# A change to a kernel

A Trainium2 kernel in Tile. Each change is traced through the code before it is run; then its result is given, and at the end why.

## The inputs

From the reference program:

~~~python
kernel_name = 'mk_gnn_preln_d1_gnn_r8_e85c33'
_drawn_inputs = setup_inputs
def setup_inputs(seed: int=0):
    np.random.seed(seed)
    _w = jnp.asarray
    def _rec_inputs():
        import jax
        import jax.numpy as jnp
        _gk = jax.random.key(seed)
        x = -6.415e-05 + 1 * jax.random.normal(jax.random.fold_in(_gk, 1), (1250, 1024), jnp.float32)
        src = jax.random.randint(jax.random.fold_in(_gk, 2), (20000,), 0, 1250, jnp.int32)
        dst = jax.random.randint(jax.random.fold_in(_gk, 3), (20000,), 0, 1250, jnp.int32)
        _o = jnp.argsort(dst, stable=True)
        src = src[_o]
        dst = dst[_o]
        edge_type_8 = jax.random.randint(jax.random.fold_in(_gk, 12), (20000,), 0, 8, jnp.int32)
        return (x, src, dst, edge_type_8)
    x, src, dst, edge_type_8 = _rec_inputs()
    def _L0_gnn_setup():
        import jax, jax.numpy as jnp
        import numpy as np
        N, D, R, E = (1250, 1024, 8, 10000)
        def _rgcn(x, edge_index, edge_type, weight, root, bias):
            src, dst = (edge_index[0], edge_index[1])
            msgs = x[src]
            out = x @ root + bias
            n = x.shape[0]
            for r in range(weight.shape[0]):
                mask = (edge_type == r).astype(x.dtype)
                sums = jax.ops.segment_sum(msgs * mask[:, None], dst, num_segments=n)
                cnt = jax.ops.segment_sum(mask, dst, num_segments=n)
                mean = sums / jnp.maximum(cnt, 1.0)[:, None]
                out = out + mean @ weight[r]
            return out
        key = jax.random.key(seed)
        ks = jax.random.split(key, 8)
        s = 1.0 / np.sqrt(D)
        x = jax.random.normal(ks[0], (N, D), dtype=jnp.float32)
        edge_index = jax.random.randint(ks[1], (2, E), 0, N, dtype=jnp.int64)
        edge_type = jax.random.randint(ks[2], (E,), 0, R, dtype=jnp.int64)
        weight = jax.random.normal(ks[3], (R, D, D), dtype=jnp.float32) * s
        root = jax.random.normal(ks[4], (D, D), dtype=jnp.float32) * s
        bias = jnp.zeros((D,), dtype=jnp.float32)
        w_gate = jax.random.normal(ks[5], (2 * D, D), dtype=jnp.float32) * (1.0 / np.sqrt(2 * D))
        b_gate = jnp.zeros((D,), dtype=jnp.float32)
        return {'x': x, 'edge_index': edge_index, 'edge_type': edge_type, 'weight': weight, 'root': root, 'bias': bias, 'w_gate': w_gate, 'b_gate': b_gate}
    _L0_gnn_all = _L0_gnn_setup()
    _L0_gnn_in = {k: v for k, v in _L0_gnn_all.items() if k in ('weight', 'root', 'bias', 'w_gate', 'b_gate')}
    del _L0_gnn_all
    return {'x': x, 'src': src, 'dst': dst, 'edge_type_8': edge_type_8, 'L0_gnn_weight': _L0_gnn_in['weight'], 'L0_gnn_root': _L0_gnn_in['root'], 'L0_gnn_bias': _L0_gnn_in['bias'], 'L0_gnn_w_gate': _L0_gnn_in['w_gate'], 'L0_gnn_b_gate': _L0_gnn_in['b_gate']}
def setup_inputs(seed=0):
    import zlib
    import numpy as np
    out = dict(_drawn_inputs(seed))
    spreads = {'L0_gnn_bias': (0.0, 0.1), 'L0_gnn_b_gate': (0.0, 0.1)}
    factors = {}
    for name, (base, spread) in spreads.items():
        noise = np.random.default_rng([zlib.crc32(name.encode()), seed]).standard_normal(out[name].shape)
        drawn = base * np.exp(spread * noise) if base else spread * noise
        out[name] = jnp.asarray(drawn.astype(out[name].dtype))
    for name, factor in factors.items():
        out[name] = (out[name] * factor).astype(out[name].dtype)
    return out
~~~

## The kernel

This version passes the check below.

~~~python
from contextlib import ExitStack
from itertools import zip_longest
import concourse.bass as bass
import concourse.tile as tile
from concourse import mybir
from concourse.masks import make_identity
from concourse._compat import with_exitstack
F32 = mybir.dt.float32
BF16 = mybir.dt.bfloat16
I32 = mybir.dt.int32
AF = mybir.ActivationFunctionType
OP = mybir.AluOpType
AX = mybir.AxisListType
EPS = 1e-5
@with_exitstack
def tile_rgcn_highway(
    ctx: ExitStack,
    tc: tile.TileContext,
    x: bass.AP,
    src: bass.AP,
    dst: bass.AP,
    etype: bass.AP,
    weight: bass.AP,
    root: bass.AP,
    bias: bass.AP,
    w_gate: bass.AP,
    b_gate: bass.AP,
    out: bass.AP,
):
    nc = tc.nc
    P = 128
    N, D = x.shape
    R = weight.shape[0]
    E = src.shape[0]
    KC = D // P
    KQ = KC // 2
    Q = D // 2
    ND = -(-N // P)
    NP = ND // 2
    NCH = -(-E // P)
    EL = E - (NCH - 1) * P
    G = 3
    R0 = (0, 3, 6, R)
    K = ((20, 10, 8, 7, 7, 6, 5, 5, 4, 3), (20, 10, 8, 7, 7, 6, 5, 5, 4, 3),
         (16, 7, 6, 5, 4, 4, 3, 3, 2, 2))
    SLOTS = max(max(k) for k in K)
    WIDE = SLOTS + R
    MORE = 4
    KEYS = ND * P
    NHI = G * ND
    NTB = R * ND
    FAR = 1 << 20
    CG = 4
    A11, A12, A22, S1, S2, S3, S4 = range(7)
    A21 = S3
    def nrows(d):
        return min(P, N - d * P)
    def block(d):
        return slice(d * P, d * P + nrows(d))
    def nedges(c):
        return P if c < NCH - 1 else EL
    const = ctx.enter_context(tc.tile_pool(name="const", bufs=1))
    keep = ctx.enter_context(tc.tile_pool(name="keep", bufs=1))
    wpool = ctx.enter_context(tc.tile_pool(name="wpool", bufs=1))
    rows = ctx.enter_context(tc.tile_pool(name="rows", bufs=4))
    dram = ctx.enter_context(tc.tile_pool(name="dram", bufs=1, space=bass.MemoryType.DRAM))
    psum = ctx.enter_context(tc.tile_pool(name="psum", bufs=1, space=bass.MemoryType.PSUM))
    h_dram = dram.tile([N, D], F32, name="h_dram")
    u_dram = dram.tile([N, D], F32, name="u_dram")
    hr_dram = dram.tile([N, D], F32, name="hr_dram")
    z_dram = dram.tile([N, D], F32, name="z_dram")
    keys_dram = dram.tile([NCH * P], I32, name="keys_dram")
    los_dram = dram.tile([NCH * P], I32, name="los_dram")
    y = [dram.tile([(R0[g + 1] - R0[g]) * N, D], F32, name=f"y{g}") for g in range(G)]
    table = dram.tile([G * KEYS * WIDE, 1], I32, name="table")
    table_more = dram.tile([G * KEYS * MORE, 1], I32, name="table_more")
    val_dram = dram.tile([G, KEYS], F32, name="val_dram")
    node_dram = [dram.tile([KEYS, 1], I32, name=f"node_dram{g}") for g in range(G)]
    def bank():
        return psum.tile([P, 512], F32, name="ps", bufs=6)
    wbuf = [wpool.tile([P, KQ, Q], F32, name=f"w{i}") for i in range(9)]
    class Factors:
        def __init__(self, w, old=None):
            self.w, self.old = w, old
        def load(self, i, j, to):
            queue = nc.scalar if self.old else nc.sync
            queue.dma_start(to, self.w[i * Q:(i + 1) * Q, j * Q:(j + 1) * Q]
                            .rearrange("(k p) n -> p k n", p=P))
            return to
        def load_first(self):
            old = self.old
            if old is None:
                free = wbuf
                self.place = dict(b11=free[0], t3=free[1], b22=free[2], t1=free[3], t2=free[4],
                                  b21=free[5], t4=free[6])
                self.spare = free[7:]
            else:
                p = old.place
                self.place = dict(b11=old.spare[0], t3=old.spare[1], b22=p["b11"], t1=p["t1"],
                                  t2=p["t2"], b21=p["b22"], t4=p["t3"])
                self.spare = [p["b21"], p["t4"]]
            p = self.place
            self.of = {A11: p["b11"], A12: p["b21"], S4: p["b22"], S1: p["t1"], S2: p["t2"],
                       S3: p["t3"], A22: p["t4"]}
            self.load(0, 0, p["b11"])
            self.load(0, 1, p["t3"])
        def load_b22(self):
            self.load(1, 1, self.place["b22"])
        def load_b21(self):
            self.load(1, 0, self.place["b21"])
        def make_t1(self):
            p = self.place
            nc.vector.tensor_sub(p["t1"], p["t3"], p["b11"])
        def make_t2_t3(self):
            p = self.place
            nc.vector.tensor_sub(p["t2"], p["b22"], p["t1"])
            nc.vector.tensor_sub(p["t3"], p["b22"], p["t3"])
        def make_t4(self):
            p = self.place
            nc.vector.tensor_sub(p["t4"], p["b21"], p["t2"])
    def transposed(aop, part, of, n):
        for half, to in enumerate(((A11, A12), (A21, A22))[part]):
            p = bank().rearrange("p (k f) -> p k f", k=KQ)
            for i in range(KQ):
                k = KQ * half + i
                nc.tensor.transpose(p[:, i, :n], of[:n, k * P:(k + 1) * P], ident[:n, :n])
            copy = nc.vector.tensor_copy if half else nc.scalar.copy
            copy(aop[:, to, :, :n], p[:, :, :n])
            if n < P:
                nc.gpsimd.memset(aop[:, to, :, n:], 0.0)
    def left(aop):
        nc.vector.tensor_add(aop[:, S1], aop[:, A21], aop[:, A22])
        nc.vector.tensor_sub(aop[:, S2], aop[:, S1], aop[:, A11])
        nc.vector.tensor_sub(aop[:, S3], aop[:, A11], aop[:, A21])
        nc.vector.tensor_sub(aop[:, S4], aop[:, A12], aop[:, S2])
    def product(aop, w, to, between=lambda j: None):
        c11, c12 = to[0][:, :Q], to[0][:, Q:]
        c21, c22 = to[1][:, :Q], to[1][:, Q:]
        step = [0]
        def add(b, i, fresh=False):
            for k in range(KQ):
                nc.tensor.matmul(b, aop[:, i, k, :], w.of[i][:, k, :], start=(fresh and k == 0),
                                 stop=(k == KQ - 1), skip_group_check=True)
        def done():
            between(step[0])
            step[0] += 1
        b, c = bank(), bank()
        add(b, A11, True)
        nc.scalar.copy(c11, b)
        done()
        add(c, S1, True)
        nc.scalar.copy(c22, c)
        done()
        add(b, S2)
        nc.scalar.copy(c12, b)
        done()
        add(c, S4)
        nc.vector.tensor_add(c12, c12, c)
        done()
        add(b, S3)
        d = rows.tile([P, Q], F32, name="part", bufs=2)
        nc.scalar.copy(d, b)
        nc.vector.tensor_add(c22, c22, d)
        done()
        a = bank()
        add(a, A12, True)
        nc.vector.tensor_add(c11, c11, a)
        done()
        add(b, A22)
        nc.scalar.copy(c21, b)
        done()
    mats = [weight[0], root] + [weight[r] for r in range(1, R)] + [w_gate[D:, :], w_gate[:D, :]]
    ROOT = 1
    NM = len(mats)
    fac = []
    for w in mats:
        fac.append(Factors(w, fac[-1] if fac else None))
    def step(s, i, between=lambda j: None):
        def beside(j):
            new = fac[s + 1]
            if i == 0 and j == 2 and s > 0:
                fac[s].make_t4()
            if i == 0 and j == 3:
                new.load_first()
            if i == NP - 1:
                if j == 0:
                    new.load_b22()
                elif j == 1:
                    new.make_t1()
                elif j == 3:
                    new.load_b21()
                elif j == 5:
                    new.make_t2_t3()
            between(j)
        t = [rows.tile([P, D], F32, name="row") for _ in range(2)]
        product(h_op[i], fac[s], t, between=beside)
        for part in range(2):
            d = i + part * NP
            n = nrows(d)
            at = slice(d * P, d * P + n)
            if s == NM - 2:
                to = z_dram[at, :]
            elif s == ROOT:
                to = hr_dram[at, :]
            else:
                r = s - (s > ROOT)
                g = max(k for k in range(G) if R0[k] <= r)
                o = (r - R0[g]) * N + d * P
                to = y[g][o:o + n, :]
            nc.sync.dma_start(to, t[part][:n])
    steps = iter([(s, i) for s in range(NM - 1) for i in range(NP)])
    ident = const.tile([P, P], F32, name="ident")
    make_identity(nc, ident)
    eps = const.tile([P, 1], F32, name="eps")
    nc.gpsimd.memset(eps, EPS)
    key_col = const.tile([P, NCH], F32, name="key_col")
    row_col = const.tile([P, NCH], I32, name="row_col")
    rank = const.tile([P, NCH], F32, name="rank")
    node = const.tile([P, G, ND], I32, name="node")
    node_key = const.tile([P, G, ND], I32, name="node_key")
    idx = const.tile([P, G, ND, WIDE], I32, name="idx")
    rcp = idx.bitcast(F32)[:, :, :, SLOTS:]
    w_of = const.tile([P, G, ND, SLOTS], F32, name="w_of")
    most = const.tile([P, 2], F32, name="most")
    n_pass = const.tile([1, 1], I32, name="n_pass")
    h_op = [keep.tile([P, 7, KQ, P], F32, name=f"h_op{i}") for i in range(NP)]
    def rows_of(to, of, at):
        nc.gpsimd.indirect_dma_start(
            out=to, out_offset=None, in_=of,
            in_offset=bass.IndirectOffsetOnAxis(ap=at, axis=0))
    def to_rows(of, frm, at, group):
        ins = nc.gpsimd.indirect_dma_start(
            out=of, out_offset=bass.IndirectOffsetOnAxis(ap=at, axis=0), in_=frm, in_offset=None)
        tc.declare_no_dep(ins.ins, group=group, reason="rows differ")
        tc.add_to_no_dep_group(group, ins.ins)
    def slot_rows(g, of, to):
        for d in range(ND):
            rows_of(to[:, d, :], of, node_key[:, g, d:d + 1])
    def slot_weights(g, at, w, t, drc):
        n = at.shape[2]
        for r in range(R0[g], R0[g + 1]):
            by, to = rcp[:, g, :, r], w
            if r > R0[g]:
                by, to = drc, t
                nc.vector.tensor_sub(drc, rcp[:, g, :, r], rcp[:, g, :, r - 1])
            nc.vector.scalar_tensor_tensor(to, at, float((r - R0[g]) * N),
                                           by[:, :, None].to_broadcast([P, ND, n]),
                                           op0=OP.is_ge, op1=OP.mult)
            if r > R0[g]:
                nc.vector.tensor_add(w, w, t)
        nc.vector.scalar_tensor_tensor(w, at, float(FAR), w, op0=OP.is_lt, op1=OP.mult)
    table_rows = table.rearrange("(k s) o -> k (s o)", s=WIDE)
    more_rows = table_more.rearrange("(k s) o -> k (s o)", s=MORE)
    with ExitStack() as early:
        ix1 = early.enter_context(tc.tile_pool(name="ix1", bufs=1))
        first_part = early.enter_context(ExitStack())
        xpool = first_part.enter_context(tc.tile_pool(name="xpool", bufs=3))
        def load_x(i):
            ts = []
            for part in range(2):
                d = i + part * NP
                n = nrows(d)
                t = xpool.tile([P, D], F32, name="xt")
                nc.sync.dma_start(t[:n], x[d * P:d * P + n, :])
                ts.append(t)
            return ts
        def normed(i, ts):
            for part in range(2):
                d = i + part * NP
                n = nrows(d)
                xt = ts[part]
                st = xpool.tile([P, 2, 6], F32, name="st")
                for j in range(2):
                    nc.vector.bn_stats(st[:n, j, :], xt[:n, j * Q:(j + 1) * Q])
                mv = xpool.tile([P, 2], F32, name="mv")
                nc.vector.bn_aggr(mv[:n], st[:n].rearrange("p a b -> p (a b)"))
                sd = xpool.tile([P, 1], F32, name="sd")
                nc.scalar.activation(sd[:n], mv[:n, 1:2], AF.Sqrt, bias=eps[:n])
                rs = xpool.tile([P, 1], F32, name="rs")
                nc.vector.reciprocal(rs[:n], sd[:n])
                less = xpool.tile([P, 1], F32, name="less")
                nc.vector.scalar_tensor_tensor(less[:n], mv[:n, 0:1], -1.0, rs[:n],
                                               op0=OP.mult, op1=OP.mult)
                nc.scalar.activation(xt[:n], xt[:n], AF.Relu, scale=rs[:n], bias=less[:n])
                nc.sync.dma_start(h_dram[d * P:d * P + n, :], xt[:n])
        def factored(i, ts):
            for part in range(2):
                transposed(h_op[i], part, ts[part], nrows(i + part * NP))
            left(h_op[i])
        xs = {0: load_x(0)}
        fac[0].load_first()
        fac[0].load_b22()
        fac[0].load_b21()
        xs[1] = load_x(1)
        normed(0, xs[0])
        factored(0, xs[0])
        fac[0].make_t1()
        fac[0].make_t2_t3()
        fac[0].make_t4()
        tb_col = ix1.tile([P, NCH], F32, name="tb_col")
        less_lo = ix1.tile([P, NCH], F32, name="less_lo")
        hi_col = ix1.tile([P, NCH], F32, name="hi_col")
        first = ix1.tile([P, NCH], F32, name="first")
        io = ix1.tile([P, P], F32, name="io")
        pid = ix1.tile([P, 1], F32, name="pid")
        less_pid = ix1.tile([P, 1], F32, name="less_pid")
        before = ix1.tile([P, P], F32, name="before")
        runs = ix1.tile([P, NHI + NTB], F32, name="runs")
        def columns():
            with tc.tile_pool(name="ix0", bufs=1) as ix0:
                far = ix0.tile([P, G * ND * WIDE // 4], I32, name="far")
                nc.gpsimd.memset(far, FAR)
                for t in table.rearrange("(a p f) o -> a p (f o)", a=4, p=P):
                    nc.sync.dma_start(t, far)
                C2 = NCH - P
                ed, f = {}, {}
                for name, of, pad in (("dst", dst, G * KEYS), ("typ", etype, R), ("src", src, 0)):
                    t = ix0.tile([P, 2, P], I32, name=f"e_{name}")
                    nc.gpsimd.memset(t[:, 1, :], pad)
                    nc.sync.dma_start(t[:, 0, :], of[:P * P].rearrange("(c p) -> c p", p=P))
                    nc.sync.dma_start(t[:C2 - 1, 1, :],
                                        of[P * P:(NCH - 1) * P].rearrange("(c p) -> c p", p=P))
                    nc.sync.dma_start(t[C2 - 1:C2, 1, :EL], of[None, (NCH - 1) * P:])
                    ed[name] = t
                yield
                for name in ("dst", "typ", "src"):
                    f[name] = ix0.tile([P, 2, P], F32, name=f"f_{name}")
                    nc.vector.tensor_copy(f[name], ed[name])
                late = ix0.tile([P, 2, P], F32, name="late")
                nc.vector.tensor_single_scalar(late, f["typ"], float(R0[1]), op=OP.is_ge)
                for g in range(2, G):
                    nc.vector.scalar_tensor_tensor(late, f["typ"], float(R0[g]), late,
                                                   op0=OP.is_ge, op1=OP.add)
                key = ix0.tile([P, 2, P], F32, name="key")
                nc.vector.scalar_tensor_tensor(key, late, float(KEYS), f["dst"],
                                               op0=OP.mult, op1=OP.add)
                key_i = ix0.tile([P, 2, P], I32, name="key_i")
                nc.vector.tensor_copy(key_i, key)
                lo_i = ix0.tile([P, 2, P], I32, name="lo_i")
                nc.vector.tensor_single_scalar(lo_i, key_i, P - 1, op=OP.bitwise_and)
                for to, of in ((keys_dram, key_i), (los_dram, lo_i)):
                    nc.sync.dma_start(to[:P * P].rearrange("(c p) -> c p", p=P), of[:, 0, :])
                    nc.sync.dma_start(to[P * P:].rearrange("(c p) -> c p", p=P), of[:C2, 1, :])
                yield
                blk_i = ix0.tile([P, 2, P], I32, name="blk_i")
                nc.vector.tensor_single_scalar(blk_i, ed["dst"], 7, op=OP.arith_shift_right)
                blk = ix0.tile([P, 2, P], F32, name="blk")
                nc.vector.tensor_copy(blk, blk_i)
                row = ix0.tile([P, 2, P], F32, name="row")
                nc.vector.scalar_tensor_tensor(row, f["typ"], float(N), f["src"],
                                               op0=OP.mult, op1=OP.add)
                for g in range(1, G):
                    less = late
                    nc.vector.tensor_scalar(less, f["typ"], float(R0[g]),
                                            float((R0[g - 1] - R0[g]) * N),
                                            op0=OP.is_ge, op1=OP.mult)
                    nc.vector.tensor_add(row, row, less)
                tb = ix0.tile([P, 2, P], F32, name="tb")
                nc.vector.scalar_tensor_tensor(tb, f["typ"], float(ND), blk,
                                               op0=OP.mult, op1=OP.add)
                yield
                for of, to in ((key, key_col), (row, row_col), (tb, tb_col)):
                    p = bank()
                    nc.tensor.transpose(p[:, :P], of[:, 0, :], ident)
                    nc.tensor.transpose(p[:, P:P + C2], of[:C2, 1, :], ident[:C2, :C2])
                    nc.vector.tensor_copy(to, p[:, :NCH])
                yield
                kcol_i = ix0.tile([P, NCH], I32, name="kcol_i")
                nc.vector.tensor_copy(kcol_i, key_col)
                part_i = ix0.tile([P, NCH], I32, name="part_i")
                nc.vector.tensor_single_scalar(part_i, kcol_i, P - 1, op=OP.bitwise_and)
                nc.vector.tensor_single_scalar(less_lo, part_i, -1.0, op=OP.mult)
                nc.vector.tensor_single_scalar(part_i, kcol_i, 7, op=OP.arith_shift_right)
                nc.vector.tensor_copy(hi_col, part_i)
                nc.vector.tensor_single_scalar(first, key_col, float(WIDE), op=OP.mult)
                nc.gpsimd.iota(io, pattern=[[1, P]], base=0, channel_multiplier=0,
                               allow_small_or_imprecise_dtypes=True)
                nc.gpsimd.iota(pid, pattern=[[0, 1]], base=0, channel_multiplier=1,
                               allow_small_or_imprecise_dtypes=True)
                nc.vector.tensor_scalar(before, io, pid, None, op0=OP.is_lt)
                nc.vector.tensor_single_scalar(less_pid, pid, -1.0, op=OP.mult)
                yield
        def slots(ix):
            now = {}
            seen = {-1: ix.tile([P, CG, NHI + NTB], F32, name="seen", bufs=3)}
            nc.vector.memset(seen[-1][:, CG - 1, :], 0.0)
            ng = -(-NCH // CG)
            def chunks(j):
                return range(j * CG, min(j * CG + CG, NCH))
            def one_hots(j):
                c0, c1 = j * CG, chunks(j)[-1] + 1
                m = c1 - c0
                is_lo = ix.tile([P, CG, P], BF16, name="is_lo")
                for i in range(m):
                    nc.scalar.activation(is_lo[:, i, :], io, AF.Abs,
                                         bias=less_lo[:, c0 + i:c0 + i + 1])
                nc.scalar.activation(is_lo[:, :m, :], is_lo[:, :m, :], AF.Relu, scale=-1.0,
                                     bias=1.0)
                is_at = ix.tile([P, CG, NHI + NTB], BF16, name="is_at", bufs=4)
                for t, of, width in ((is_at[:, :, :NHI], hi_col, NHI),
                                     (is_at[:, :, NHI:], tb_col, NTB)):
                    nc.vector.tensor_tensor(t[:, :m, :],
                                            of[:, c0:c1, None].to_broadcast([P, m, width]),
                                            io[:, None, :width].to_broadcast([P, m, width]),
                                            op=OP.is_equal)
                now[j] = dict(is_lo=is_lo, is_at=is_at)
            def count(j):
                cs, o = chunks(j), now[j]
                m = len(cs)
                p = psum.tile([P, CG, P], F32, name="ps_n", bufs=1)[:, :, :NHI + NTB]
                for i in range(m):
                    nc.tensor.matmul(p[:, i, :], o["is_lo"][:, i, :], o["is_at"][:, i, :],
                                     start=True, stop=True)
                seen[j] = ix.tile([P, CG, NHI + NTB], F32, name="seen", bufs=3)
                for i in range(m):
                    was = seen[j][:, i - 1, :] if i else seen[j - 1][:, CG - 1, :]
                    nc.vector.tensor_add(seen[j][:, i, :], was, p[:, i, :])
                if j == ng - 1:
                    nc.vector.tensor_copy(runs, seen[j][:, m - 1, :])
            def load_keys(j):
                c0, m = j * CG, len(chunks(j))
                for name, of in (("k_bc", keys_dram), ("l_bc", los_dram)):
                    t = now[j][name] = ix.tile([P, CG, P], I32, name=name, bufs=3)
                    nc.sync.dma_start(t[:, :m, :].rearrange("p c e -> p (c e)"),
                                      of[None, c0 * P:(c0 + m) * P].to_broadcast([P, m * P]))
            def as_int(j):
                m = len(chunks(j))
                s_i = now[j]["s_i"] = ix.tile([P, CG, NHI], I32, name="s_i")
                nc.scalar.copy(s_i[:, 0, :], seen[j - 1][:, CG - 1, :NHI])
                if m > 1:
                    nc.scalar.copy(s_i[:, 1:m, :], seen[j][:, :m - 1, :NHI])
            def split(j):
                m, o = len(chunks(j)), now[j]
                s_2 = o["s_2"] = ix.tile([P, CG, 2, NHI], I32, name="s_2")
                for a, mask in enumerate((-P, P - 1)):
                    nc.vector.tensor_single_scalar(s_2[:, :m, a, :], o["s_i"][:, :m, :], mask,
                                                   op=OP.bitwise_and)
            def as_bf16(j):
                m, o = len(chunks(j)), now[j]
                s_b = o["s_b"] = ix.tile([P, CG, 2, NHI], BF16, name="s_b")
                nc.scalar.copy(s_b[:, :m], o["s_2"][:, :m])
            def to_los(j):
                m, o = len(chunks(j)), now[j]
                to_lo = o["to_lo"] = ix.tile([P, CG, P], BF16, name="to_lo")
                nc.scalar.activation(to_lo[:, :m, :], o["l_bc"][:, :m, :], AF.Abs, bias=less_pid)
                nc.scalar.activation(to_lo[:, :m, :], to_lo[:, :m, :], AF.Relu, scale=-1.0,
                                     bias=1.0)
            def place(j):
                cs, o = chunks(j), now.pop(j)
                m, c0 = len(cs), cs[0]
                c1 = c0 + m
                p = psum.tile([P, 512], F32, name="ps_q", bufs=1)
                for i in range(m):
                    nc.tensor.matmul(p[:, i * 2 * NHI:(i + 1) * 2 * NHI], o["to_lo"][:, i, :],
                                     o["s_b"][:, i].rearrange("p a b -> p (a b)"),
                                     start=True, stop=True)
                q = p[:, :CG * 2 * NHI].rearrange("p (c a b) -> p c a b", a=2, b=NHI)
                own = ix.tile([P, CG, 2, NHI], F32, name="own", bufs=1)
                nc.vector.tensor_tensor(
                    own[:, :m], q[:, :m],
                    o["is_at"][:, :m, None, :NHI].to_broadcast([P, m, 2, NHI]), op=OP.mult)
                o2 = ix.tile([P, CG], F32, name="o2")
                nc.vector.reduce_sum(o2[:, :m], own[:, :m].rearrange("p c a b -> p c (a b)"),
                                     axis=AX.X)
                for i, c in enumerate(cs):
                    junk = ix.tile([P, P], F32, name="junk", bufs=1)
                    nc.vector.scalar_tensor_tensor(junk, o["k_bc"][:, i, :], key_col[:, c:c + 1],
                                                   before, op0=OP.is_equal, op1=OP.mult,
                                                   accum_out=rank[:, c:c + 1])
                nc.vector.tensor_add(rank[:, c0:c1], rank[:, c0:c1], o2[:, :m])
                over = ix.tile([P, CG], F32, name="over")
                nc.vector.tensor_single_scalar(over[:, :m], rank[:, c0:c1], float(SLOTS),
                                               op=OP.is_ge)
                at = ix.tile([P, CG], F32, name="at")
                nc.vector.tensor_add(at[:, :m], first[:, c0:c1], rank[:, c0:c1])
                at_i = ix.tile([P, CG], I32, name="at_i")
                nc.vector.scalar_tensor_tensor(at_i[:, :m], over[:, :m], float(FAR), at[:, :m],
                                               op0=OP.mult, op1=OP.add)
                for i, c in enumerate(cs):
                    n = nedges(c)
                    ins = nc.gpsimd.indirect_dma_start(
                        out=table[:, :],
                        out_offset=bass.IndirectOffsetOnAxis(ap=at_i[:n, i:i + 1], axis=0),
                        in_=row_col[:n, c:c + 1], in_offset=None,
                        bounds_check=G * KEYS * WIDE - 1, oob_is_err=False)
                    tc.declare_no_dep(ins.ins, group="scatter", reason="each edge has its own slot")
                    tc.add_to_no_dep_group("scatter", ins.ins)
            for j in range(ng + 3):
                for f, of in ((one_hots, j), (load_keys, j - 1), (as_int, j - 2), (to_los, j - 3),
                              (None, None), (count, j - 1), (split, j - 2),
                              (None, None), (as_bf16, j - 2), (place, j - 3)):
                    if f is None:
                        yield
                    elif 0 <= of < ng:
                        f(of)
        def order():
            with tc.tile_pool(name="sort", bufs=1) as sp:
                ids = sp.tile([P, ND], I32, name="ids")
                nc.gpsimd.iota(ids, pattern=[[P, ND]], base=0, channel_multiplier=1)
                ids_f = sp.tile([P, ND], F32, name="ids_f")
                nc.vector.tensor_copy(ids_f, ids)
                val = sp.tile([P, NHI], F32, name="val")
                nc.vector.tensor_scalar(val, runs[:, :NHI], 63.0, 2048.0, op0=OP.min, op1=OP.mult)
                val3 = val.rearrange("p (g d) -> p g d", g=G)
                nc.vector.tensor_sub(val3, val3, ids_f[:, None, :].to_broadcast([P, G, ND]))
                nc.sync.dma_start(val_dram.rearrange("g (p d) -> p g d", p=P), val3)
                v_bc = sp.tile([P, G, KEYS], F32, name="v_bc")
                nc.sync.dma_start(v_bc.rearrange("p g k -> p (g k)"),
                                  val_dram.rearrange("(o g) k -> o (g k)", o=1)
                                  .to_broadcast([P, G * KEYS]))
                rc = sp.tile([P, ND, R], F32, name="rc")
                nc.vector.tensor_scalar_max(rc.rearrange("p d r -> p r d"),
                                            runs[:, NHI:].rearrange("p (r d) -> p r d", r=R), 1.0)
                nc.vector.reciprocal(rc, rc)
                for g in range(G):
                    nc.sync.dma_start(
                        table[g * KEYS * WIDE:(g + 1) * KEYS * WIDE]
                        .rearrange("(d p s) o -> p d (s o)", p=P, s=WIDE)[:, :, SLOTS:],
                        rc.bitcast(I32))
                one = sp.tile([P, 1], F32, name="one")
                nc.vector.memset(one, 1.0)
                yield
                yield
                pos = sp.tile([P, NHI], F32, name="pos")
                pos_i = sp.tile([P, G, ND], I32, name="pos_i")
                def places(g):
                    for d in range(ND):
                        c = g * ND + d
                        junk = sp.tile([P, KEYS], BF16, name="junk")
                        nc.vector.scalar_tensor_tensor(
                            junk, v_bc[:, g, :], val[:, c:c + 1], one.to_broadcast([P, KEYS]),
                            op0=OP.is_gt, op1=OP.mult, accum_out=pos[:, c:c + 1])
                        if d % 3 == 2:
                            yield
                    nc.vector.tensor_copy(pos_i[:, g, :], pos[:, g * ND:(g + 1) * ND])
                    for d in range(ND):
                        ins = nc.gpsimd.indirect_dma_start(
                            out=node_dram[g][:, :],
                            out_offset=bass.IndirectOffsetOnAxis(ap=pos_i[:, g, d:d + 1], axis=0),
                            in_=ids[:, d:d + 1], in_offset=None,
                            bounds_check=KEYS - 1, oob_is_err=False)
                        tc.declare_no_dep(ins.ins, group="nodes", reason="places differ")
                        tc.add_to_no_dep_group("nodes", ins.ins)
                    yield
                drc = sp.tile([P, ND], F32, name="drc")
                t = sp.tile([P, ND, SLOTS], F32, name="t")
                def load_nodes(g):
                    nc.sync.dma_start(node[:, g, :],
                                      node_dram[g].rearrange("(d p) o -> p (d o)", p=P))
                    yield
                    yield
                    nc.gpsimd.tensor_single_scalar(node_key[:, g, :], node[:, g, :], g * KEYS,
                                                   op=OP.add)
                    slot_rows(g, table_rows, idx[:, g])
                def weights(g):
                    slot_weights(g, idx[:, g, :, :SLOTS], w_of[:, g], t, drc)
                for g in range(G):
                    yield from places(g)
                    if g > 0:
                        yield from load_nodes(g - 1)
                    if g > 1:
                        weights(g - 2)
                yield
                yield
                yield from load_nodes(G - 1)
                weights(G - 2)
                for _ in range(6):
                    yield
                weights(G - 1)
                nc.vector.reduce_max(most[:, 0:1], runs[:, :NHI], axis=AX.X)
                far_k = sp.tile([P, NHI], F32, name="far_k")
                nc.vector.memset(far_k, 0.0)
                for g in range(G):
                    for d in range(ND):
                        if K[g][d] < SLOTS:
                            nc.vector.reduce_max(far_k[:, g * ND + d:g * ND + d + 1],
                                                 w_of[:, g, d, K[g][d]:], axis=AX.X)
                nc.vector.reduce_max(most[:, 1:2], far_k, axis=AX.X)
                yield
        def norms():
            for i in range(1, NP):
                if i + 1 < NP:
                    xs[i + 1] = load_x(i + 1)
                yield
                normed(i, xs[i])
                yield
                yield
                factored(i, xs[i])
            first_part.close()
        def index():
            for _ in zip_longest(columns(), norms()):
                yield
            with tc.tile_pool(name="ix", bufs=2) as ix:
                yield from slots(ix)
            yield from order()
        todo = index()
        going = [True]
        def on(j):
            if going[0]:
                going[0] = next(todo, 0) is None
        while going[0]:
            step(*next(steps), on)
    with ExitStack() as edges_part:
        gpool = edges_part.enter_context(tc.tile_pool(name="gpool", bufs=4))
        upool = edges_part.enter_context(tc.tile_pool(name="upool", bufs=4))
        bias_bc = edges_part.enter_context(tc.tile_pool(name="bpool", bufs=1)).tile(
            [P, D], F32, name="bias_bc")
        nc.sync.dma_start(bias_bc, bias[None, :].to_broadcast([P, D]))
        fresh = [4]
        def got():
            t = gpool.tile([P, D], F32, name="got")
            if fresh[0]:
                nc.gpsimd.memset(t, 0.0)
                fresh[0] -= 1
            return t
        def add_slot(u, g, d, k, at, w):
            n = nrows(d)
            t = got()
            nc.gpsimd.indirect_dma_start(
                out=t[:n], out_offset=None, in_=y[g][:, :],
                in_offset=bass.IndirectOffsetOnAxis(ap=at[:n, d, k:k + 1], axis=0),
                bounds_check=y[g].shape[0] - 1, oob_is_err=False)
            nc.vector.scalar_tensor_tensor(u[:n], t[:n], w[:n, d, k:k + 1], u[:n],
                                           op0=OP.mult, op1=OP.add)
        us = {}
        def u_rows(g, d):
            n = nrows(d)
            u = upool.tile([P, D], F32, name="u")
            rows_of(u[:n], (u_dram if g else hr_dram)[:, :], node[:n, g, d:d + 1])
            return u
        def edges(g, blocks):
            ahead = u_rows(g, blocks[0])
            for d in blocks:
                n = nrows(d)
                u = ahead
                if g == 0:
                    nc.vector.tensor_add(u[:n], u[:n], bias_bc[:n])
                for k in range(K[g][d]):
                    if k == min(2, K[g][d] - 1) and d < blocks[-1]:
                        ahead = u_rows(g, d + 1)
                    add_slot(u, g, d, k, idx[:, g], w_of[:, g])
                    yield
                if g < G - 1:
                    to_rows(u_dram[:, :], u[:n], node[:n, g, d:d + 1], f"u{g}")
                else:
                    us[d] = u
        def spread(e, total, parts):
            said = [0, 0]
            def between(j):
                said[0] += 1
                while said[1] < min(total, -(-total * said[0] // parts)):
                    next(e, None)
                    said[1] += 1
                if said[0] == parts:
                    for _ in e:
                        pass
            return between
        def passes_needed():
            p = bank()
            nc.tensor.transpose(p[:1, :P], most[:, 0:1], ident)
            nc.tensor.transpose(p[:1, P:2 * P], most[:, 1:2], ident)
            top = const.tile([1, 2], F32, name="top")
            nc.vector.reduce_max(top, p[:1, :2 * P].rearrange("o (a b) -> o a b", a=2), axis=AX.X)
            nc.vector.tensor_scalar(top[:, 0:1], top[:, 0:1], float(MORE - 1 - SLOTS), 0.0,
                                    op0=OP.add, op1=OP.max)
            nc.vector.tensor_single_scalar(top[:, 1:2], top[:, 1:2], 0.0, op=OP.is_gt)
            top_i = const.tile([1, 2], I32, name="top_i")
            nc.vector.tensor_copy(top_i, top)
            nc.vector.tensor_single_scalar(top_i[:, 0:1], top_i[:, 0:1], 2,
                                           op=OP.arith_shift_right)
            nc.vector.tensor_max(n_pass, top_i[:, 0:1], top_i[:, 1:2])
        s, i = next(steps)
        while s <= R0[1]:
            step(s, i)
            s, i = next(steps)
        for g in range(G - 1):
            last = R0[g + 2]
            if g == G - 2:
                passes_needed()
            pairs_left = sum(k < NP - 1 for k in range(i, NP)) + (last - s) * (NP - 1)
            beside = spread(edges(g, range(ND)), sum(K[g]), 7 * pairs_left)
            while s <= last:
                step(s, i, beside if i < NP - 1 else lambda j: None)
                s, i = next(steps)
        passes = nc.values_load(n_pass[0:1, 0:1], min_val=0, max_val=E // MORE,
                                skip_runtime_bounds_check_because="no more passes than edges")
        with tc.If(passes > 0):
            def further(g, d, ks, at, w):
                n = nrows(d)
                u = upool.tile([P, D], F32, name="u")
                rows_of(u[:n], u_dram[:, :], node[:n, g, d:d + 1])
                for k in ks:
                    add_slot(u, g, d, k, at, w)
                nc.gpsimd.indirect_dma_start(
                    out=u_dram[:, :],
                    out_offset=bass.IndirectOffsetOnAxis(ap=node[:n, g, d:d + 1], axis=0),
                    in_=u[:n], in_offset=None)
            for g in range(G):
                for d in range(ND):
                    if K[g][d] < SLOTS:
                        further(g, d, range(K[g][d], SLOTS), idx[:, g], w_of[:, g])
            scratch = got()
            used = [0]
            def part_of(n):
                used[0] += n
                return scratch[:, used[0] - n:used[0]]
            done = rank
            nc.vector.tensor_single_scalar(done, rank, float(-SLOTS), op=OP.add)
            far_more = part_of(G * ND * MORE).bitcast(I32)
            nc.gpsimd.memset(far_more, FAR)
            under, where, where_i = part_of(NCH), part_of(NCH), part_of(NCH).bitcast(I32)
            at_more = part_of(ND * MORE).bitcast(I32).rearrange("p (d k) -> p d k", k=MORE)
            w_more, t_more = [part_of(ND * MORE).rearrange("p (d k) -> p d k", k=MORE)
                              for _ in range(2)]
            drc = part_of(ND)
            with tc.For_i(0, passes, 1):
                nc.gpsimd.dma_start(table_more.rearrange("(p f) o -> p (f o)", p=P), far_more)
                nc.vector.tensor_single_scalar(under, done, 0.0, op=OP.is_lt)
                nc.vector.tensor_single_scalar(where, done, float(MORE), op=OP.is_ge)
                nc.vector.tensor_add(under, under, where)
                nc.vector.scalar_tensor_tensor(where, key_col, float(MORE), done,
                                               op0=OP.mult, op1=OP.add)
                nc.vector.scalar_tensor_tensor(where, under, float(FAR), where,
                                               op0=OP.mult, op1=OP.add)
                nc.vector.tensor_scalar_max(where_i, where, 0.0)
                for c in range(NCH):
                    n = nedges(c)
                    nc.gpsimd.indirect_dma_start(
                        out=table_more[:, :],
                        out_offset=bass.IndirectOffsetOnAxis(ap=where_i[:n, c:c + 1], axis=0),
                        in_=row_col[:n, c:c + 1], in_offset=None,
                        bounds_check=G * KEYS * MORE - 1, oob_is_err=False)
                for g in range(G):
                    slot_rows(g, more_rows, at_more)
                    slot_weights(g, at_more, w_more, t_more, drc)
                    for d in range(ND):
                        further(g, d, range(MORE), at_more, w_more)
                nc.vector.tensor_single_scalar(done, done, float(-MORE), op=OP.add)
        LG = G - 1
        def place_of(what, i, part):
            o = ("z", "d").index(what)
            if i % 2 == 0:
                w = fac[NM - 1].spare[o].rearrange("p k n -> p (k n)")
                return w[:, part * D:(part + 1) * D]
            return h_op[2 + o][:, 2 * part:2 * part + 2].rearrange("p a k f -> p (a k f)")
        def bgate_half(j):
            return h_op[2 + j][:, 6].rearrange("p k f -> p (k f)")
        def ready(i):
            aop = h_op[i % 2]
            for part in range(2):
                d = 2 * i + part
                transposed(aop, part, us[d], nrows(d))
            left(aop)
        def ready_rows(i):
            for part in range(2):
                d = 2 * i + part
                n = nrows(d)
                at = node[:n, LG, d:d + 1]
                zt, dt = place_of("z", i, part), place_of("d", i, part)
                ht, xt = got(), got()
                rows_of(zt[:n], z_dram[:, :], at)
                rows_of(ht[:n], h_dram[:, :], at)
                rows_of(xt[:n], x, at)
                nc.scalar.activation(dt[:n], us.pop(d)[:n], AF.Tanh)
                for j in range(2):
                    half = zt[:n, j * Q:(j + 1) * Q]
                    nc.vector.tensor_add(half, half, bgate_half(j)[:n])
                nc.vector.tensor_sub(dt[:n], dt[:n], ht[:n])
                nc.vector.tensor_mul(zt[:n], zt[:n], dt[:n])
                nc.vector.tensor_add(zt[:n], zt[:n], ht[:n])
                nc.vector.tensor_add(zt[:n], zt[:n], xt[:n])
        def pair_edges(i):
            if i >= NP:
                return iter(()), 0
            return edges(LG, (2 * i, 2 * i + 1)), K[LG][2 * i] + K[LG][2 * i + 1]
        between = [spread(*pair_edges(0), 7 * (NP - 2)), spread(*pair_edges(1), 7 * 2)]
        for _ in range(NP):
            def beside(j):
                between[i >= NP - 2](j)
                if i == NP - 1 and j == 3:
                    ready(0)
            step(s, i, beside)
            s, i = next(steps, (None, None))
        for j in range(2):
            nc.sync.dma_start(bgate_half(j), b_gate[None, j * Q:(j + 1) * Q].to_broadcast([P, Q]))
        ready_rows(0)
        for i in range(NP):
            e = spread(*pair_edges(i + 2), 3)
            def beside(j):
                if i == 0 and j == 2:
                    fac[NM - 1].make_t4()
                if j < 3:
                    e(j)
                elif j == 3 and i + 1 < NP:
                    ready(i + 1)
                    ready_rows(i + 1)
            t = [rows.tile([P, D], F32, name="row") for _ in range(2)]
            product(h_op[i % 2], fac[NM - 1], t, between=beside)
            for part in range(2):
                d = 2 * i + part
                n = nrows(d)
                zt, dt = place_of("z", i, part), place_of("d", i, part)
                for j in (1, 0):
                    at = slice(j * Q, (j + 1) * Q)
                    nc.vector.tensor_mul(t[part][:n, at], t[part][:n, at], dt[:n, at])
                    nc.vector.tensor_add(t[part][:n, at], t[part][:n, at], zt[:n, at])
                to_rows(out, t[part][:n], node[:n, LG, d:d + 1], "out")
_INS = ["x", "src", "dst", "edge_type_8", "L0_gnn_weight", "L0_gnn_root", "L0_gnn_bias",
        "L0_gnn_w_gate", "L0_gnn_b_gate"]
def kernel(**inputs):
    import numpy as _np
    import concourse.bacc as _bacc
    from concourse.bass_utils import run_bass_kernel_spmd as _run
    nc = _bacc.Bacc("TRN2", target_bir_lowering=False, num_devices=1)
    arrays, args = {}, []
    for name in _INS:
        a = _np.ascontiguousarray(inputs[name])
        arrays[f"in_{name}_dram"] = a
        args.append(nc.dram_tensor(f"in_{name}_dram", a.shape, mybir.dt.from_np(a.dtype),
                                   kind="ExternalInput").ap())
    args.append(nc.dram_tensor("out_0_dram", inputs["x"].shape, F32, kind="ExternalOutput").ap())
    with tile.TileContext(nc) as tc:
        tile_rgcn_highway(tc, *args)
    r = _run(nc, [arrays], core_ids=[0])
    return r.results[0]["out_0_dram"]
~~~

## The check

Each version is built for the chip and then run in the instruction-level simulator with its race detector on. The run must end, and the outputs must be finite and agree with the reference within bounds. A version can fail by a data race, a semaphore race, a deadlock, NaN or inf, wrong values, a read of memory that it has not written, or a refusal by the build. The simulator fills memory that was never written with NaN and refuses most reads of bytes that still belong to an earlier tile. Tile gives a tile its slot at its first write; tiles of one tag take their slots in the order in which the code first writes them, while other ready work may be reordered; a deadlock over slots is found when the kernel is built.

## Change 1, to the kernel above

~~~diff
--- before.py
+++ after.py
@@ -28,6 +28,8 @@
     out: bass.AP,
 ):
     nc = tc.nc
+    E_ = mybir.EngineType
+    ctx.enter_context(tc.manual_schedule(engines={E_.PE, E_.DVE, E_.Activation, E_.SP}))
     P = 128
     N, D = x.shape
     R = weight.shape[0]
@@ -255,15 +257,12 @@
         ix1 = early.enter_context(tc.tile_pool(name="ix1", bufs=1))
         first_part = early.enter_context(ExitStack())
         xpool = first_part.enter_context(tc.tile_pool(name="xpool", bufs=3))
-        def load_x(i):
-            ts = []
-            for part in range(2):
-                d = i + part * NP
-                n = nrows(d)
-                t = xpool.tile([P, D], F32, name="xt")
-                nc.sync.dma_start(t[:n], x[d * P:d * P + n, :])
-                ts.append(t)
-            return ts
+        def load_x(i, part):
+            d = i + part * NP
+            n = nrows(d)
+            t = xpool.tile([P, D], F32, name="xt")
+            nc.sync.dma_start(t[:n], x[d * P:d * P + n, :])
+            return t
         def normed(i, ts):
             for part in range(2):
                 d = i + part * NP
@@ -287,13 +286,14 @@
             for part in range(2):
                 transposed(h_op[i], part, ts[part], nrows(i + part * NP))
             left(h_op[i])
-        xs = {0: load_x(0)}
+        xs = {0: [load_x(0, 0), load_x(0, 1)]}
         fac[0].load_first()
         fac[0].load_b22()
         fac[0].load_b21()
-        xs[1] = load_x(1)
+        xs[1] = [load_x(1, 0)]
         normed(0, xs[0])
         factored(0, xs[0])
+        xs[1].append(load_x(1, 1))
         fac[0].make_t1()
         fac[0].make_t2_t3()
         fac[0].make_t4()
@@ -580,12 +580,14 @@
         def norms():
             for i in range(1, NP):
                 if i + 1 < NP:
-                    xs[i + 1] = load_x(i + 1)
+                    xs[i + 1] = [load_x(i + 1, 0)]
                 yield
                 normed(i, xs[i])
                 yield
                 yield
                 factored(i, xs[i])
+                if i + 1 < NP:
+                    xs[i + 1].append(load_x(i + 1, 1))
             first_part.close()
         def index():
             for _ in zip_longest(columns(), norms()):
~~~

### Trace

1. The diff, in order.
 - Hunk 1 adds `E_` and enters `tc.manual_schedule(engines={E_.PE, E_.DVE, E_.Activation, E_.SP})` on `ctx`, before every pool. By its name it keeps the written order on four queues; Pool is not listed. No buffer changes.
 - Hunk 2 makes `load_x(i, part)` load one `xt` tile (tag `xt`, `bufs=3`) and return it.
 - Hunk 3 loads (0,0), (0,1), then the weights, then (1,0); (1,1) comes after `factored(0, xs[0])`.
 - Hunk 4 does the same in `norms()`: part 0 at the head of trip i, part 1 after `factored(i, xs[i])`.

2. Operands and indices of the new `load_x`. With N=1250, ND=10, NP=5, part 1 of i=4 is block 9, with 1250-1152=98 rows. `t[:n]` and the x slice both have n rows. The DMA lines are as before.

3. Does `xs[i]` hold two tiles before `normed(i, ts)` reads `ts[1]`? xs[0] is a list of two. xs[1] gets its second by `xs[1].append(load_x(1, 1))` before `norms()` starts. Trip i=1 creates xs[2] with one tile and appends after `factored(1)`; trip 2 reads it afterwards. Trip 3 fills xs[4]; trip 4 loads nothing. Closed by the append lines.

4. What fixed order can break: a tile's first write waits for the release of an older tile of its tag. If an access to that older tile stands later in the text on the same fixed queue, the queue blocks itself. Each tag needs that test, beginning with `xt`.
 - Start: (0,0), (0,1), (1,0) fill slots 0, 1, 2. The last readers of (0,0) are the `h_dram` store and the transposes of `factored(0)`, written before load (1,1), so (1,1) can take slot 0.
 - Trip 1: (2,0) takes slot 1, whose last reader is also in `factored(0)`. (2,1) follows `factored(1)` and takes a slot of xs[1].
 - Trip 3: (4,0) needs a slot left by xs[2], finished in trip 2. (4,1) follows `factored(3)`.
 The old pair load would have placed a fourth tile on SP ahead of the stores that free one; the split avoids that. `st`, `mv`, `sd`, `rs`, `less` have 3 slots and die within their part.

5. PSUM tag `ps`, 6 slots; `ps_n` and `ps_q` make 8 banks. In `product`, `b` lives to the last `add(b, A22)`, `c` to `add(c, S4)`, and `a` starts after `S3`. Could `between` ask for a bank only `b` can yield? The worst trip is step (0,0), j=3: `columns` reaches its three transposes and `norms` its `factored(1)`, 3+4=7 banks, with `b` still live. Each of the seven is drained by copies written beside it, and `c` has already been read by the `tensor_add`. Five slots other than `b` recycle. A strict rotation would reach `b` and block, but Tile allocates from a pool of free slots, so a finished bank serves. The final loop's `ready(i + 1)` at j=3 takes four short banks, after which `a` takes another free one. Closed on allocation from free slots.

6. The pipeline in `slots`, default `bufs=2`. At trip t the written order is one_hots(t), load_keys(t-1), as_int(t-2), to_los(t-3), count(t-1), split(t-2), as_bf16(t-2), place(t-3).
 - `is_lo[t]` needs is_lo[t-2], read by count(t-2) in trip t-1.
 - `is_at[t]`, 4 slots, needs t-4, read by place(t-4) in trip t-1.
 - `k_bc`/`l_bc` for t-1, 3 slots, need t-4, used in place(t-4) and to_los(t-4), trip t-1.
 - `seen[t-1]`, 3 slots, needs seen[t-4], last read by as_int(t-3) in trip t-1. First trip: seen[-1], seen[0], seen[1] fill three; seen[2] in trip 3 needs seen[-1], read by as_int(0) in trip 2.
 - `s_i[t-2]` needs s_i[t-4], read in trip t-2; `s_2` likewise; `s_b[t-2]` needs s_b[t-4], read by place in trip t-1; `to_lo[t-3]` needs t-5, read in trip t-2.
 With NCH=157, ng=40, and the last trips only drop calls. All predecessors lie earlier in the text.

7. Tag `u`, 4 slots. The groups before the last hold the current and `ahead` blocks. In the last group, us[0..3] fill four by the end of the z step; `ready(0)` and `ready_rows(0)` stand before the final loop, and the Tanh pops us[0], us[1]. At i=0 pair 2 takes those two; at j=3 `ready_rows(1)` frees us[2], us[3] before pair 3. Closed by the written order. Tag `got`, 4 slots: each is read at once; `scratch` pins one inside the If and three remain. Tag `row`, 4 slots: two per step, stored at its end; `part` has two, used immediately.

8. Weights. `wbuf` tiles are persistent, so only data dependencies apply. `load_b22` at j=0 overwrites old b11 after the A11 matmuls; `make_t1` at j=1 follows S1; `load_b21` at j=3 overwrites old b22 after S4; `make_t2_t3` at j=5 follows S2 and S3. All backward. The ACT queue now holds its copies behind `load_first` if that waits, which costs time only.

9. Does anything lose its wait? Manual order removes no tracked dependency: Tile still adds the semaphores. `declare_no_dep` covers only Pool scatters to distinct rows, unchanged. Pool remains scheduled, and its memsets and gathers depend on lines written before them.

10. Pools: `ix0` closes when `columns` ends, in the same zip round order as before; `first_part` closes after trip 4; `ix` and `sort` open later. Their first writes wait only on earlier lines. Space does not grow. How `manual_schedule` treats `tc.If` and `tc.For_i` is not in the printed lines; the written order inside them runs backward in its dependencies too.

11. Forecast: no fault follows. The riskiest new access is the load of (i+1,1) into a slot of `xt`; it is closed by standing after `factored(i, xs[i])`. The remaining doubt is a slot deadlock in `ps`, or a builder refusal of fixed order around the If. A pass is expected.

Verdict before the run: it passes the check (chance of passing: 79 in 100).

### Result

The version passed the check.

## Why change 1 passed

A near version deadlocked:

~~~text
DeadlockException: Deadlock detected!
Tile xt_135 (needed by I-136, InstDMACopy from kernel.py::266) is waiting for a slot of tag 'xt' (without tag= or offset=, a tile's tag is its name) of pool 'xpool' (bufs=3); all of that tag's slots are held by xt_125, xt_127, xt_133.
If the tiles on a line above must be live at the same time, raise bufs= for their tag or give some of them another tag.
  line 824, in kernel: with tile.TileContext(nc) as tc:
~~~

From that version to this one:

~~~diff
--- before.py
+++ after.py
@@ -258,13 +258,10 @@
         first_part = early.enter_context(ExitStack())
         xpool = first_part.enter_context(tc.tile_pool(name="xpool", bufs=3))
-        def load_x(i):
-            ts = []
-            for part in range(2):
-                d = i + part * NP
-                n = nrows(d)
-                t = xpool.tile([P, D], F32, name="xt")
-                nc.sync.dma_start(t[:n], x[d * P:d * P + n, :])
-                ts.append(t)
-            return ts
+        def load_x(i, part):
+            d = i + part * NP
+            n = nrows(d)
+            t = xpool.tile([P, D], F32, name="xt")
+            nc.sync.dma_start(t[:n], x[d * P:d * P + n, :])
+            return t
         def normed(i, ts):
             for part in range(2):
@@ -290,11 +287,12 @@
                 transposed(h_op[i], part, ts[part], nrows(i + part * NP))
             left(h_op[i])
-        xs = {0: load_x(0)}
+        xs = {0: [load_x(0, 0), load_x(0, 1)]}
         fac[0].load_first()
         fac[0].load_b22()
         fac[0].load_b21()
-        xs[1] = load_x(1)
+        xs[1] = [load_x(1, 0)]
         normed(0, xs[0])
         factored(0, xs[0])
+        xs[1].append(load_x(1, 1))
         fac[0].make_t1()
         fac[0].make_t2_t3()
@@ -583,5 +581,5 @@
             for i in range(1, NP):
                 if i + 1 < NP:
-                    xs[i + 1] = load_x(i + 1)
+                    xs[i + 1] = [load_x(i + 1, 0)]
                 yield
                 normed(i, xs[i])
@@ -589,4 +587,6 @@
                 yield
                 factored(i, xs[i])
+                if i + 1 < NP:
+                    xs[i + 1].append(load_x(i + 1, 1))
             first_part.close()
         def index():
~~~

The place that could most easily break is tag `xt`, three slots, under a fixed order on SP. The near version wrote `xs[1] = load_x(1)`, two loads, ahead of `normed(0, xs[0])`. With both tiles of xs[0] live that asks for four tiles. By the message `xt_125`, `xt_127` and `xt_133` hold the slots and `xt_135` waits at the DMA. In creation order these are likely (0,0), (0,1), (1,0) and (1,1). A slot of xs[0] frees only after `nc.sync.dma_start(h_dram[...], xt[:n])` and the transposes. Those stores sit on the same SP queue, behind the waiting load.

The passing version loads (1,1) by `xs[1].append(load_x(1, 1))` after `factored(0, xs[0])`, so every access to (0,0) is written earlier. Trips of `norms()` repeat this: one tile at the head, the second after `factored(i, xs[i])`. A pair loaded at the head of trip 1 would again be a fourth tile ahead of the stores in `normed(1, ...)`; the near version stopped earlier, so that was not run.

The rule comes from the message and the code: a slot wait at the head of a fixed queue must not depend on an instruction written later on that queue.

On a chip. No chip run of this version is shown, and a pass in the simulator leaves that open.

The trace in hindsight. The forecast was right. Step 4 decided it: it counts three slots, places the fourth load after `factored(0)`, and says the old pair load stood "ahead of the stores that free one"; the message shows that fourth tile waiting, and the code shows the stores behind it. The result settles the doubts of step 11, a slot deadlock in `ps` and a builder refusal around the If. Step 10 left open how `manual_schedule` treats `tc.If` and `tc.For_i`.

To carry over. When a change fixes the written order of a queue, check for each tag that a load needing a reused slot stands after every access that frees that slot, stores on the same queue included.
